# A change to a kernel

A Trainium2 kernel in Tile. Each change is traced through the code before it is run; then its result is given, and at the end why.

## The inputs

From the reference program:

~~~python
kernel_name = 'mk_adj_resnorm_d2_adj_512_c753b2'
def setup_inputs(seed: int = 0):
    np.random.seed(seed)
    _w = jnp.asarray
    def _rec_inputs():
        import jax
        import jax.numpy as jnp
        _gk = jax.random.key(seed)
        x = 7.22e-05 + 1 * jax.random.normal(jax.random.fold_in(_gk, 1), (128, 128, 512), jnp.float32)
        _w = (1.0 + jnp.arange(128, dtype=jnp.float32)) ** -0.5
        _w = _w / _w.mean()
        _pij = jnp.clip(0.03125 * _w[:, None] * _w[None, :], 0.0, 1.0)
        _a = jax.random.uniform(jax.random.fold_in(_gk, 2), (128, 128, 128)) < _pij
        adj = _a.astype(jnp.int32)
        return x, adj
    x, adj = _rec_inputs()
    def _L0_gnn_setup():
        import jax, jax.numpy as jnp
        import numpy as np
        EMBED_DIM = 512
        N_HEADS = 8
        HEAD_DIM = EMBED_DIM // N_HEADS
        NEG_INF = -1000000000.0
        key = jax.random.key(seed)
        ks = jax.random.split(key, 10)
        bs, n_agents = (64, 256)
        inputs = jax.random.normal(ks[0], (bs, n_agents, EMBED_DIM), dtype=jnp.float32)
        adj = jax.random.randint(ks[1], (bs, n_agents, n_agents), 0, 2, dtype=jnp.int32)
        s = 1.0 / np.sqrt(EMBED_DIM)
        Wq = jax.random.normal(ks[2], (EMBED_DIM, EMBED_DIM), dtype=jnp.float32) * s
        Wk = jax.random.normal(ks[3], (EMBED_DIM, EMBED_DIM), dtype=jnp.float32) * s
        Wv = jax.random.normal(ks[4], (EMBED_DIM, EMBED_DIM), dtype=jnp.float32) * s
        Wo = jax.random.normal(ks[5], (EMBED_DIM, EMBED_DIM), dtype=jnp.float32) * s
        bq = jnp.zeros((EMBED_DIM,), jnp.float32)
        bk = jnp.zeros((EMBED_DIM,), jnp.float32)
        bv = jnp.zeros((EMBED_DIM,), jnp.float32)
        bo = jnp.zeros((EMBED_DIM,), jnp.float32)
        return {'inputs': inputs, 'adj': adj, 'Wq': Wq, 'bq': bq, 'Wk': Wk, 'bk': bk, 'Wv': Wv, 'bv': bv, 'Wo': Wo, 'bo': bo}
    _L0_gnn_all = _L0_gnn_setup()
    _L0_gnn_in = {k: v for k, v in _L0_gnn_all.items() if k in ('Wq', 'bq', 'Wk', 'bk', 'Wv', 'bv', 'Wo', 'bo', )}
    del _L0_gnn_all
    def _L1_gnn_setup():
        import jax, jax.numpy as jnp
        import numpy as np
        ALPHA = 0.2
        def _leaky(x):
            return jnp.where(x >= 0, x, ALPHA * x)
        key = jax.random.key(seed)
        k1, k2, k3, k4 = jax.random.split(key, 4)
        B, N, F_in, F_out = (4, 2048, 512, 512)
        h = jax.random.normal(k1, (B, N, F_in), dtype=jnp.float32)
        W = jax.random.normal(k2, (F_in, F_out), dtype=jnp.float32) * 0.05
        a = jax.random.normal(k3, (2 * F_out, 1), dtype=jnp.float32) * 0.05
        adj = jax.random.randint(k4, (B, N, N), 0, 2, dtype=jnp.int32)
        return {'h': h, 'W': W, 'a': a, 'adj': adj}
    _L1_gnn_all = _L1_gnn_setup()
    _L1_gnn_in = {k: v for k, v in _L1_gnn_all.items() if k in ('W', 'a', )}
    del _L1_gnn_all
    return {
        "x": x,
        "adj": adj,
        "L0_gnn_Wq": _L0_gnn_in["Wq"],
        "L0_gnn_bq": _L0_gnn_in["bq"],
        "L0_gnn_Wk": _L0_gnn_in["Wk"],
        "L0_gnn_bk": _L0_gnn_in["bk"],
        "L0_gnn_Wv": _L0_gnn_in["Wv"],
        "L0_gnn_bv": _L0_gnn_in["bv"],
        "L0_gnn_Wo": _L0_gnn_in["Wo"],
        "L0_gnn_bo": _L0_gnn_in["bo"],
        "L1_gnn_W": _L1_gnn_in["W"],
        "L1_gnn_a": _L1_gnn_in["a"],
    }
~~~

## The kernel

This version passes the check below.

~~~python
from contextlib import ExitStack
import concourse.bass as bass
import concourse.tile as tile
from concourse import mybir
from concourse.masks import make_identity
from concourse._compat import with_exitstack
F32 = mybir.dt.float32
BF16 = mybir.dt.bfloat16
I32 = mybir.dt.int32
AF = mybir.ActivationFunctionType
ALU = mybir.AluOpType
AX = mybir.AxisListType
PSUM = bass.MemoryType.PSUM
H = 8
GROUP = 4
EPS = 1e-5
ALPHA = 0.2
BIG = -1e30
@with_exitstack
def kernel_body(
    ctx: ExitStack,
    tc: tile.TileContext,
    x: bass.AP,
    adj: bass.AP,
    Wq: bass.AP,
    bq: bass.AP,
    Wk: bass.AP,
    bk: bass.AP,
    Wv: bass.AP,
    bv: bass.AP,
    Wo: bass.AP,
    bo: bass.AP,
    W1: bass.AP,
    a1: bass.AP,
    out: bass.AP,
):
    nc = tc.nc
    B, P, D = x.shape
    assert P == 128 and B % GROUP == 0 and D == 4 * P
    NC = D // P
    HD = D // H
    HALF = D // 2
    QSCALE = 1.0 / float(HD) ** 0.5
    const = ctx.enter_context(tc.tile_pool(name="const", bufs=1))
    big = ctx.enter_context(tc.tile_pool(name="big", bufs=2))
    work = ctx.enter_context(tc.tile_pool(name="work", bufs=1))
    small = ctx.enter_context(tc.tile_pool(name="small", bufs=3))
    dram = ctx.enter_context(tc.tile_pool(name="dram", bufs=3, space=bass.MemoryType.DRAM))
    ps_mm = ctx.enter_context(tc.tile_pool(name="ps_mm", bufs=5, space=PSUM))
    ps_st = ctx.enter_context(tc.tile_pool(name="ps_st", bufs=1, space=PSUM))
    def psum(name):
        return ps_mm.tile([P, D], F32, name=name, tag="mm")
    ident = const.tile([P, P], F32, name="ident")
    make_identity(nc, ident)
    mhalf = const.tile([P, 1], F32, name="mhalf")
    nc.gpsimd.memset(mhalf, -0.5)
    b_rows = small.tile([2 * NC, P], F32, name="b_rows", tag="e", bufs=1)
    b_cols = const.tile([P, 2, NC], F32, name="b_cols")
    def turn_biases():
        p_b = psum("p_b")
        nc.tensor.transpose(p_b[:, : 2 * NC], b_rows, ident[: 2 * NC, : 2 * NC])
        nc.vector.tensor_scalar_mul(b_cols[:, 0, :], p_b[:, :NC], QSCALE)
        nc.vector.tensor_copy(b_cols[:, 1, :], p_b[:, NC : 2 * NC])
    def load_blocks(w, columns, queue, spread_rows=True, only=None):
        for o, t in enumerate(columns):
            if only not in (None, o):
                continue
            if spread_rows:
                rows = w.rearrange("(q k c i) (o f) -> o q i k c f", q=4, k=2, c=2, o=2)
                for q in range(4):
                    queue.dma_start(t[32 * q : 32 * q + 32, :, :, :HALF], rows[o, q])
            else:
                rows = w.rearrange("(k c p) (o f) -> o k p c f", k=2, c=2, o=2)
                for k in range(2):
                    queue.dma_start(t[:, k, :, :HALF], rows[o, k])
    PLACE = (0, 1, 3, 6, 2, 5, 4)
    def right_blocks(t):
        return [
            lambda: nc.vector.tensor_sub(t[2], t[2], t[0]),
            lambda: nc.vector.tensor_sub(t[5], t[3], t[2]),
            lambda: nc.vector.tensor_sub(t[4], t[5], t[0]),
            lambda: nc.vector.tensor_sub(t[6], t[1], t[5]),
        ]
    def places(w):
        return [w[:, n] for n in range(7)]
    def columns(w):
        return w[:, 0:2], w[:, 2:4]
    wq = const.tile([P, 7, 2, HALF], F32, name="wq")
    wk = const.tile([P, 7, 2, HALF], F32, name="wk")
    wo = const.tile([P, 7, 2, HALF], F32, name="wo")
    w1 = const.tile([P, 7, 2, HALF + 1], F32, name="w1")
    wv = dram.tile([7, P, 2, HALF], F32, name="wv", bufs=1)
    bo_b = const.tile([P, D], F32, name="bo_b")
    def load_wv():
        tiles = [big.tile([P, 2, 2, HALF], F32, name="wv_t", tag="v", bufs=3) for _ in range(3)]
        tiles.append(work.tile([P, 2, 2, HALF], F32, name="wv_t", tag="paT"))
        t = [tiles[n // 2][:, n % 2] for n in range(7)]
        load_blocks(Wv, tiles[:2], nc.sync)
        def write(n):
            return lambda: nc.sync.dma_start(wv[n], t[PLACE[n]])
        ops = right_blocks(t)
        return [write(0)] + ops + [write(n) for n in (4, 5, 1, 6, 3, 2)]
    def load_bias():
        nc.sync.dma_start(bo_b, bo.partition_broadcast(P))
        return [lambda: nc.vector.tensor_sub(bo_b[:, HALF:], bo_b[:, HALF:], bo_b[:, :HALF])]
    def load_w1():
        load_blocks(W1, columns(w1), nc.sync)
        a_b = work.tile([P, 2, D], F32, name="a_b", tag="x1T")
        nc.sync.dma_start(
            a_b.rearrange("p s f -> p (s f)"),
            a1.rearrange("f o -> (f o)").partition_broadcast(P),
        )
        sums = small.tile([P, 2, 2, 2, 2], F32, name="wa", bufs=1)
        def dots(k, o, c):
            def run():
                for s in range(2):
                    scr = work.tile([P, HALF], F32, name="wa_scr", tag="x1S")
                    nc.vector.scalar_tensor_tensor(
                        scr,
                        w1[:, 2 * o + k, c, :HALF],
                        1.0,
                        a_b[:, s, o * HALF : (o + 1) * HALF],
                        op0=ALU.mult,
                        op1=ALU.mult,
                        accum_out=sums[:, s, k, o, c : c + 1],
                    )
            return run
        def last_column(k, o):
            def run():
                for c in range(2):
                    nc.vector.tensor_add(
                        w1[:, 2 * o + k, c, HALF:],
                        sums[:, o, k, 0, c : c + 1],
                        sums[:, o, k, 1, c : c + 1],
                    )
            return run
        every = [(k, o) for k in range(2) for o in range(2)]
        ops = [dots(k, o, c) for k, o in every for c in range(2)]
        return ops + [last_column(k, o) for k, o in every] + right_blocks(places(w1))
    X, XT, XS, Q, K, V, MF, OT, X1T, X1, WH = ({} for _ in range(11))
    def spread(src):
        z = work.tile([P, 4, P], F32, name="xz", bufs=3)
        block = src.rearrange("(a i) (q e) -> q i a e", i=32, q=4)
        for q in range(4):
            nc.sync.dma_start(z[32 * q : 32 * q + 32], block[q])
        return z
    def transpose_blocks(dst, z):
        nc.vector.transpose(
            dst.rearrange("p c (a i) -> p a c i", i=32),
            z.rearrange("p a (c i) -> p a c i", i=32),
        )
    def load_x(b):
        X[b] = spread(x[b])
    def load_residual(b):
        X1[b] = work.tile([P, D], F32, name="x1", bufs=7)
        nc.sync.dma_start(X1[b], x[b])
    def transpose_x(b):
        g, j = divmod(b, GROUP)
        if j == 0:
            XT[g] = big.tile([P, NC, GROUP * P], F32, name="xT")
        transpose_blocks(XT[g][:, :, j * P : (j + 1) * P], X.pop(b))
    def sum_x(g):
        sums = big.tile([P, 3, 2, 2 * P], F32, name="xS")
        XS[g], ops = left_blocks(XT[g], sums)
        return lambda: [op() for op in ops]
    def left_blocks(xT, sums):
        xt = xT.rearrange("p (i c) (h t) -> p i h c t", i=2, h=2)
        a11, a12, a21, a22 = (xt[:, i, h] for h in range(2) for i in range(2))
        ops = [
            lambda: nc.gpsimd.tensor_add(sums[:, 0], a21, a22),
            lambda: nc.gpsimd.tensor_sub(sums[:, 1], sums[:, 0], a11),
            lambda: nc.gpsimd.tensor_sub(sums[:, 2], a11, a21),
            lambda: nc.gpsimd.tensor_sub(a21, a12, sums[:, 1]),
        ]
        return (a11, a12, a21, a22, sums[:, 0], sums[:, 1], sums[:, 2]), ops
    ORDER = (
        ("p1", "t0"),
        ("p5",),
        ("p6", "t2"),
        ("p2", "c11"),
        ("p7", "t3", "c22"),
        ("p4", "c21"),
        ("p3", "c12"),
    )
    def strassen(bank, multiply, read, add):
        p, t = {}, {}
        def product(role, n, start=False):
            def run():
                if start:
                    p[role] = bank(role)
                multiply(p[role], n, start)
            return run
        def copy(name, o):
            def run():
                t[name] = read(name, p["y"], o)
            return run
        def block(h, o, role, name=None):
            return lambda: add(h, o, p[role], t.get(name))
        return {
            "p1": product("y", 0, True),
            "t0": copy("t0", 0),
            "p5": product("w", 4, True),
            "p6": product("y", 5),
            "t2": copy("t2", 1),
            "p2": product("x", 1, True),
            "c11": block(0, 0, "x", "t0"),
            "p7": product("y", 6),
            "t3": copy("t3", 1),
            "c22": block(1, 1, "w", "t3"),
            "p4": product("y", 3),
            "c21": block(1, 0, "y"),
            "p3": product("w", 2),
            "c12": block(0, 1, "w", "t2"),
        }
    def in_order(pieces):
        def step(names):
            return lambda: [pieces[name]() for name in names]
        return [step(names) for names in ORDER]
    def copy_out(dst, p, o, bias):
        if bias is None:
            nc.scalar.copy(dst, p)
            return
        for m in range(2):
            col = bias[:, 2 * o + m : 2 * o + m + 1]
            nc.scalar.activation(dst[:, m, :], p[:, m, :], AF.Identity, bias=col)
    def group_product(g, turn, weight, out, transposed_out, bias=None):
        def bank(role):
            tag = "abc"[("ywx".index(role) - turn) % 3]
            return ps_st.tile([P, 2, 2 * P], F32, name=f"st_{role}", tag=tag)
        def multiply(p, n, start):
            w, xs = weight(n), XS[g][n]
            for m in range(2):
                cols = slice(m * P, (m + 1) * P)
                for kc in range(2):
                    lhs, rhs = xs[:, kc, cols], w[:, kc, :]
                    if transposed_out:
                        lhs, rhs = w[:, kc, cols], xs[:, kc, :]
                    nc.tensor.matmul(
                        p[:, m, :],
                        lhs,
                        rhs,
                        start=start and m == 0 and kc == 0,
                        stop=True,
                        skip_group_check=True,
                    )
        def read(name, p, o):
            t = work.tile([P, 2, 2 * P], F32, name=f"st_{name}")
            copy_out(t, p, o, bias)
            return t
        def add(h, o, p, t):
            if t is None:
                copy_out(out(h, o), p, o, bias)
            else:
                nc.vector.tensor_add(out(h, o), p, t)
        return strassen(bank, multiply, read, add)
    def products(g):
        for h in range(2):
            Q[g, h] = big.tile([P, NC, HALF], F32, name="qT", bufs=4)
            K[g, h] = big.tile([P, NC, HALF], F32, name="kT", bufs=3)
            V[g, h] = big.tile([P, 2, D], F32, name="v", bufs=3)
        def features_first(dst):
            return lambda h, o: dst[g, h][:, 2 * o : 2 * o + 2, :]
        def tokens_first(dst):
            return lambda h, o: dst[g, h][:, :, o * HALF : (o + 1) * HALF]
        ring, todo = {}, [0, 4, 5, 1, 6, 3, 2]
        def fetch():
            if todo:
                n = todo.pop(0)
                ring[n] = work.tile([P, 2, HALF], F32, name="wv_n", bufs=3)
                nc.sync.dma_start(ring[n], wv[n])
        pieces = [
            group_product(g, 3 * g, lambda n: wq[:, PLACE[n]], features_first(Q), True, b_cols[:, 0, :]),
            group_product(g, 3 * g + 1, lambda n: wk[:, PLACE[n]], features_first(K), True),
            group_product(g, 3 * g + 2, ring.pop, tokens_first(V), False),
        ]
        chains = [in_order(chain) for chain in pieces]
        def with_fetch(step, n=1):
            def run():
                step()
                for _ in range(n):
                    fetch()
            return run
        chains[1][0] = with_fetch(chains[1][0], 2)
        chains[2][0] = with_fetch(chains[2][0])
        chains[1][5] = with_fetch(chains[1][5])
        for n in (1, 2, 3):
            chains[2][n] = with_fetch(chains[2][n])
        order = [chains[0][n] for n in ((0, 3, 1, 2, 4) if g == 0 else range(5))]
        if g == 0:
            first = order[0]
            order[0] = lambda: (first(), other_half())
        order += [chains[1][0], *chains[0][5:], *chains[1][1:5]]
        order += [chains[2][0], chains[1][6], chains[1][5], *chains[2][1:5]]
        return order + chains[2][5:], pieces[2], fetch
    def pair_product(xs, w, add, bias=None, home=None, bank=None):
        width = w.shape[-1]
        def multiply(p, n, start):
            start = start and (bias is None or n == 1)
            for kc in range(2):
                nc.tensor.matmul(
                    p[:, :width],
                    xs()[n][:, kc, :],
                    w[:, PLACE[n], kc, :],
                    start=start and kc == 0,
                    stop=True,
                    skip_group_check=True,
                )
        def read_out(name, p, o):
            t = home(name) if home else work.tile([P, HALF + 1], F32, name=f"pr_{name}")
            nc.scalar.copy(t[:, :width], p[:, :width])
            return t[:, :width]
        ready = {}
        def biased(role, half):
            def run():
                ready[role] = psum(f"p_{role}")
                nc.scalar.copy(ready[role][:, :HALF], bias[:, half * HALF : (half + 1) * HALF])
            return run
        def get_bank(role):
            if role in ready:
                return ready.pop(role)
            return bank(role) if bank else psum(f"p_{role}")
        pieces = strassen(
            get_bank,
            multiply,
            read_out,
            lambda h, o, p, t: add(h, o, p[:, :width], t),
        )
        if bias is not None:
            pieces["by"], pieces["bw"] = biased("y", 0), biased("w", 1)
        return pieces
    def load_mask(b):
        MF[b] = small.tile([P, P], I32, name="adj", bufs=2)
        nc.sync.dma_start(MF[b], adj[b])
    def mask_float(b):
        a = MF[b]
        MF[b] = small.tile([P, P], BF16, name="mf", bufs=9)
        nc.scalar.copy(MF[b], a)
    def mask(b):
        nc.vector.tensor_scalar(MF[b], MF[b], 0.0, BIG, ALU.is_le, ALU.mult)
    class Softmax:
        def __init__(self, b, homes=None):
            self.b = b
            self.homes = homes
        def tile(self, name, shape):
            home = self.homes and self.homes.get(name)
            return home(shape) if home else work.tile(shape, F32, name=name)
        def scores(self):
            b = self.b
            q, k = (a[b // GROUP, b % GROUP // 2] for a in (Q, K))
            cols = slice(b % 2 * P, (b % 2 + 1) * P)
            self.lg = [psum(f"lg{r}").rearrange("p (c k) -> p c k", c=NC) for r in range(2)]
            for c in range(NC):
                for r in range(2):
                    rows = slice(r * HD, (r + 1) * HD)
                    nc.tensor.matmul(
                        self.lg[r][:, c, :],
                        q[rows, c, cols],
                        k[rows, c, cols],
                        start=c == 0,
                        stop=True,
                        skip_group_check=True,
                    )
        def add(self, r):
            if r == 0:
                self.pa = self.tile("pa", [P, 4, H, 32])
            by_head = self.pa.rearrange("p b h k -> p h b k")
            mf = MF[self.b].rearrange("p (b k) -> p b k", b=4)
            nc.vector.tensor_add(
                by_head[:, r * NC : (r + 1) * NC],
                self.lg[r].rearrange("p c (b k) -> p c b k", b=4),
                mf.unsqueeze(1).to_broadcast([P, NC, 4, 32]),
            )
        def reduce(self):
            by_head = self.pa.rearrange("p b h k -> p h b k")
            self.nmax = small.tile([P, H], F32, name="nmax", bufs=4)
            nc.vector.tensor_reduce(self.nmax, by_head, AX.XY, ALU.max, negate=True)
            self.sums = small.tile([P, H], F32, name="sums", bufs=4)
            self.rs = small.tile([P, H], F32, name="rs", bufs=4)
        def maxima(self):
            self.add(0)
            self.add(1)
            self.reduce()
        def exp(self, *heads):
            for h in heads:
                nc.scalar.activation(
                    self.pa[:, :, h, :],
                    self.pa[:, :, h, :],
                    AF.Exp,
                    bias=self.nmax[:, h : h + 1],
                    accum_out=self.sums[:, h : h + 1],
                )
        def reciprocals(self, half):
            heads = slice(half * NC, (half + 1) * NC)
            nc.vector.reciprocal(self.rs[:, heads], self.sums[:, heads])
        def divide(self, *heads):
            for h in heads:
                nc.scalar.activation(
                    self.pa[:, :, h, :], self.pa[:, :, h, :], AF.Copy, scale=self.rs[:, h : h + 1]
                )
        def store(self):
            self.d = dram.tile([P, 4, H * 32], F32, name="pa_dram")
            nc.sync.dma_start(self.d, self.pa.rearrange("p b h k -> p b (h k)"))
        def fetch(self):
            self.paz = self.tile("paz", [P, 4, H * 32])
            block = self.d.rearrange("(a i) b e -> b i a e", i=32)
            for k in range(4):
                nc.sync.dma_start(self.paz[32 * k : 32 * k + 32], block[k])
        def spread(self):
            self.store()
            self.fetch()
        def transpose(self):
            self.paT = self.tile("paT", [P, H, P])
            nc.vector.transpose(
                self.paT.rearrange("p h (a i) -> p a h i", i=32),
                self.paz.rearrange("p a (h k) -> p a h k", k=32),
            )
        def attend(self):
            b = self.b
            v = V[b // GROUP, b % GROUP // 2][:, b % 2, :]
            self.oT = psum("p_oT").rearrange("p (c q) -> p c q", c=NC)
            for c in range(NC):
                for r in range(2):
                    h = 2 * c + r
                    nc.tensor.matmul(
                        self.oT[r * HD : (r + 1) * HD, c, :],
                        v[:, h * HD : (h + 1) * HD],
                        self.paT[:, r * NC + c, :],
                        start=c == 0,
                        stop=True,
                        skip_group_check=True,
                    )
        def copy(self):
            pair, h = divmod(self.b, 2)
            if h == 0:
                OT[pair] = self.tile("oT", [P, NC, 2 * P])
            for c in range(NC):
                nc.scalar.activation(
                    OT[pair][:, c, h * P : (h + 1) * P],
                    self.oT[:, c, :],
                    AF.Identity,
                    bias=b_cols[:, 1, c : c + 1],
                )
        def sum(self, *which):
            for n in which:
                pair_blocks(OT, self.b // 2, "oS")[1][n]()
    sum_homes = {}
    def pair_blocks(T, pair, name):
        if not isinstance(T[pair], tuple):
            home = sum_homes.get((name, pair))
            shape = [P, 3, 2, P]
            T[pair] = left_blocks(T[pair], home(shape) if home else work.tile(shape, F32, name=name))
        return T[pair]
    class Norm:
        def __init__(self, src, on_scalar=False):
            self.src, self.on_scalar = src, on_scalar
        def stats(self):
            st = small.tile([P, 6], F32, name="st", bufs=4)
            nc.vector.bn_stats(st, self.src)
            self.mv = small.tile([P, 2], F32, name="mv", bufs=4)
            nc.vector.bn_aggr(self.mv, st)
        def rstd(self):
            ve = small.tile([P, 1], F32, name="ve", bufs=4)
            nc.gpsimd.tensor_scalar_add(ve, self.mv[:, 1:2], EPS)
            self.r = small.tile([P, 1], F32, name="rstd", bufs=4)
            nc.gpsimd.tensor_tensor(self.r, ve, mhalf, ALU.pow)
            if self.on_scalar:
                minus = small.tile([P, 1], F32, name="minus", bufs=4)
                nc.gpsimd.tensor_scalar_mul(minus, self.mv[:, 0:1], -1.0)
                self.shift = small.tile([P, 1], F32, name="shift", bufs=4)
                nc.gpsimd.tensor_tensor(self.shift, minus, self.r, ALU.mult)
        def apply(self):
            if self.on_scalar:
                nc.scalar.activation(
                    self.src, self.src, AF.Identity, bias=self.shift, scale=self.r
                )
                return
            nc.vector.tensor_scalar(
                self.src, self.src, self.mv[:, 0:1], self.r, ALU.subtract, ALU.mult
            )
    class LayerZero:
        def __init__(self, pair, homes=None, on_scalar=False):
            self.pair = pair
            self.on_scalar = on_scalar
            self.homes = homes or {}
            self.y = self.norms = None
            self.d = {}
            pieces = pair_product(lambda: pair_blocks(OT, pair, "oS")[0], wo, self.add, bo_b)
            for name, piece in pieces.items():
                setattr(self, name, piece)
        def residual(self, h, src, o=None):
            dst = X1[2 * self.pair + h]
            if o is not None:
                dst = dst[:, o * HALF : (o + 1) * HALF]
            nc.vector.scalar_tensor_tensor(dst, src, 0.0, dst, op0=ALU.max, op1=ALU.add)
        def add(self, h, o, p, t):
            if h == 0:
                if o == 0:
                    home = self.homes.get("y")
                    self.y = home([P, D]) if home else work.tile([P, D], F32, name="y")
                nc.vector.tensor_add(self.y[:, o * HALF : (o + 1) * HALF], p, t)
                if o == 1:
                    self.residual(0, self.y)
            elif o == 1:
                nc.vector.tensor_add(t, p, t)
                self.residual(1, t, 1)
            else:
                self.residual(1, p, 0)
        def stats(self, h):
            self.norms = self.norms or [
                Norm(X1[2 * self.pair + n], self.on_scalar) for n in range(2)
            ]
            self.norms[h].stats()
        def rstd(self, h):
            self.norms[h].rstd()
        def apply(self, h):
            self.norms[h].apply()
        def store(self, h):
            self.d[h] = dram.tile([P, D], F32, name="x1_dram", bufs=4)
            nc.sync.dma_start(self.d[h], X1[2 * self.pair + h])
        def fetch(self, h):
            X[2 * self.pair + h, 1] = spread(self.d[h])
        def transpose(self, h):
            if self.pair not in X1T:
                home = self.homes.get("x1T")
                X1T[self.pair] = (
                    home([P, NC, 2 * P]) if home else work.tile([P, NC, 2 * P], F32, name="x1T")
                )
            dst = X1T[self.pair][:, :, h * P : (h + 1) * P]
            transpose_blocks(dst, X.pop((2 * self.pair + h, 1)))
        def sum(self, *which):
            for n in which:
                pair_blocks(X1T, self.pair, "x1S")[1][n]()
        def steps(self):
            steps = in_order(vars(self))
            p4, p3 = steps[5:]
            def with_norm_1():
                p4()
                self.stats(1)
                self.rstd(1)
            def with_norm_0():
                p3()
                self.stats(0)
                self.rstd(0)
                self.apply(1)
                self.store(1)
                later.append(self)
            return steps[:5] + [with_norm_1, with_norm_0]
        def go_back(self):
            self.apply(0)
            self.store(0)
            self.fetch(1)
            self.fetch(0)
    class LayerOne:
        def __init__(self, pair, home=None, bank=None):
            def add(h, o, p, t):
                b = 2 * pair + h
                if b not in WH:
                    WH[b] = work.tile([P, 2, HALF + 1], F32, name="wh", bufs=4)
                dst = WH[b][:, o, :]
                if t is None:
                    nc.scalar.copy(dst, p)
                else:
                    nc.vector.tensor_add(dst, p, t)
            pieces = pair_product(lambda: pair_blocks(X1T, pair, "x1S")[0], w1, add, home=home, bank=bank)
            for name, piece in pieces.items():
                setattr(self, name, piece)
        def steps(self):
            return in_order(vars(self))
    class Edge:
        def __init__(self, b, homes=None, on_scalar=False):
            self.b = b
            self.homes = homes or {}
            self.on_scalar = on_scalar
        def tile(self, name, shape, pool, bufs):
            home = self.homes.get(name)
            return home(shape) if home else pool.tile(shape, F32, name=name, bufs=bufs)
        def sender(self):
            self.s = WH[self.b][:, :, HALF : HALF + 1]
            self.e = self.tile("e", [P, P], small, 1)
            nc.scalar.activation(self.e, MF.pop(self.b), AF.Identity, bias=self.s[:, 0, :])
        def turn(self):
            self.p = psum("p_e")[:, :P]
            nc.tensor.transpose(self.p, self.e, ident)
        def add(self):
            nc.scalar.activation(self.e, self.p, AF.Identity, bias=self.s[:, 1, :])
        def maxima(self):
            e = self.e
            self.att = self.tile("att", [P, P], small, 2)
            nc.vector.scalar_tensor_tensor(self.att, e, ALPHA, e, op0=ALU.mult, op1=ALU.max)
            self.nmax = small.tile([P, 1], F32, name="nmax1", bufs=4)
            nc.vector.tensor_reduce(self.nmax, self.att, AX.X, ALU.max, negate=True)
        def exp(self):
            self.total = small.tile([P, 1], F32, name="total", bufs=4)
            nc.scalar.activation(self.att, self.att, AF.Exp, bias=self.nmax, accum_out=self.total)
        def divide(self):
            rt = small.tile([P, 1], F32, name="rt", bufs=4)
            nc.vector.reciprocal(rt, self.total)
            nc.vector.tensor_scalar(self.att, self.att, rt, None, ALU.mult)
        def product(self):
            self.ph = psum("p_h")
            wh = WH.pop(self.b)[:, :, :HALF]
            nc.tensor.matmul(
                self.ph.rearrange("p (o f) -> p o f", o=2), self.att, wh, start=True, stop=True
            )
        def copy(self):
            self.z = self.tile("z", [P, D], work, 1)
            nc.scalar.copy(self.z, self.ph)
        def residual(self):
            z = self.z
            nc.vector.scalar_tensor_tensor(z, z, ALPHA, z, op0=ALU.mult, op1=ALU.max)
            nc.vector.tensor_add(z, z, X1.pop(self.b))
        def stats(self):
            self.norm = Norm(self.z, self.on_scalar)
            self.norm.stats()
        def rstd(self):
            self.norm.rstd()
        def apply(self):
            self.norm.apply()
        def store(self):
            nc.sync.dma_start(out[self.b], self.z)
    def on(b):
        return 0 <= b < B
    engines = {
        mybir.EngineType.PE,
        mybir.EngineType.DVE,
        mybir.EngineType.Activation,
        mybir.EngineType.SP,
        mybir.EngineType.Pool,
    }
    ctx.enter_context(tc.manual_schedule(engines=engines))
    class Nothing:
        def __getattr__(self, name):
            return lambda *args: None
    none = Nothing()
    group_steps = []
    later = []
    sums = []
    def x1_sums():
        while sums:
            sums.pop().sum(0, 1, 2, 3)
    zero = {}
    chores = []
    sm = fin = edge = coming = none
    def x_turns(t):
        if t < 0:
            return {-3: (), -2: (4,), -1: (5, 6, 7)}[t]
        return [b for b in [(), (t + 7, t + 8), (t + 8,), (t + 8,)][t % GROUP] if on(b)]
    x_rows = [work.tile([P, 2, D], F32, name="x_rows", tag=tag) for tag in ("pa", "paz")]
    for b in range(2):
        nc.sync.dma_start(x_rows[0][:, b, :], x[b])
    nc.sync.dma_start(b_rows[:NC, :], bq.rearrange("(c p) -> c p", p=P))
    nc.sync.dma_start(b_rows[NC:, :], bv.rearrange("(c p) -> c p", p=P))
    load_blocks(Wq, columns(wq), nc.scalar, only=0)
    for b in range(2):
        nc.scalar.dma_start(x_rows[1][:, b, :], x[2 + b])
    load_blocks(Wq, columns(wq), nc.sync, only=1)
    load_blocks(Wk, columns(wk), nc.sync)
    XT[0] = big.tile([P, NC, GROUP * P], F32, name="xT")
    def order_features(b):
        rows = x_rows[b // 2][:, b % 2, :]
        turned = work.tile([P, D], F32, name="x_turned", tag="xz", bufs=3)
        nc.vector.tensor_copy(
            turned.rearrange("p (c q i) -> p c q i", q=4, c=4),
            rows.rearrange("p (q c i) -> p c q i", q=4, c=4),
        )
        return turned
    def transpose_rows(b, turned, copy):
        p = psum("p_x").rearrange("p (c k) -> p c k", c=NC)
        for c in range(NC):
            nc.tensor.transpose(p[:, c, :], turned[:, c * P : (c + 1) * P], ident)
        copy(XT[0][:, :, b * P : (b + 1) * P], p)
    def scale(n):
        nc.vector.tensor_scalar_mul(wq[:, n], wq[:, n], QSCALE)
    wq_sums = right_blocks(places(wq))
    turned = [order_features(b) for b in range(2)]
    transpose_rows(0, turned[0], nc.vector.tensor_copy)
    transpose_rows(1, turned[1], nc.scalar.copy)
    turn_biases()
    scale(0)
    scale(1)
    add_x = sum_x(0)
    def other_half():
        for b in (2, 3):
            transpose_rows(b, order_features(b), nc.scalar.copy)
        scale(2)
        wq_sums[0]()
        add_x()
        scale(3)
        for op in wq_sums[1:]:
            op()
    chores += right_blocks(places(wk)) + load_wv()
    END = B - GROUP
    for t in range(-3, END):
        pair_steps = []
        if t % GROUP == 1 and on(t + 3):
            group_steps, v_pieces, fetch_v = products((t + 3) // GROUP)
        if t % 2 == 1 and on(t - 3):
            pair_steps = zero[(t - 3) // 2] = LayerZero((t - 3) // 2)
            pair_steps = pair_steps.steps()
        if t % 2 == 0 and on(t - 6):
            pair_steps = LayerOne((t - 6) // 2).steps()
        def group(n=1):
            for _ in range(min(n, len(group_steps))):
                group_steps.pop(0)()
            for _ in range(min(3 * n if t == -3 else n, len(chores))):
                chores.pop(0)()
        def pair(n=1):
            for _ in range(min(n, len(pair_steps))):
                pair_steps.pop(0)()
        if on(t + 1):
            load_mask(t + 1)
        if t == -1:
            load_blocks(Wo, columns(wo), nc.sync, spread_rows=False)
            late_chores = right_blocks(places(wo)) + load_bias()
        if t == 1:
            late_chores = load_w1()
        if t in (0, 2):
            chores += late_chores
        last, sm = sm, Softmax(t) if on(t) else none
        sm.scores()
        if t % 2 == 1 and on(t - 3):
            zero[(t - 3) // 2].by()
            zero[(t - 3) // 2].bw()
        while later:
            later.pop(0).go_back()
        if t < 3:
            sm.maxima()
            group(2)
            if on(t - 2):
                load_residual(t - 2)
            if t == 0 and on(GROUP):
                sum_x(1)()
            sm.exp(0, 1, 2, 3)
            last.transpose()
            group()
            sm.reciprocals(0)
            sm.exp(4, 5, 6, 7)
            sm.reciprocals(1)
            sm.divide(0, 1, 2)
            group()
            last.attend()
            sm.divide(3, 4)
            last.copy()
            if t % 2 == 0 and t > 0:
                last.sum(0, 1, 2, 3)
            sm.divide(5, 6, 7)
            if on(t + 1):
                mask_float(t + 1)
        else:
            sm.maxima()
            group()
            edge = coming
            edge.turn()
            edge.add()
            fin.residual()
            if on(t - 2):
                load_residual(t - 2)
            edge.maxima()
            fin.stats()
            fin.rstd()
            x1_sums()
            if t % GROUP == 0 and on(t + GROUP):
                sum_x(t // GROUP + 1)()
            pair()
            sm.exp(0, 1, 2, 3)
            edge.exp()
            pair()
            sm.exp(4, 5)
            last.transpose()
            group()
            sm.reciprocals(0)
            pair()
            sm.exp(6)
            fin.apply()
            fin.store()
            sm.exp(7)
            edge.divide()
            pair()
            sm.reciprocals(1)
            sm.divide(0, 1, 2, 3)
            group()
            sm.divide(4, 5)
            pair()
            sm.divide(6, 7)
            if on(t + 1):
                mask_float(t + 1)
            group()
        sm.spread()
        for b in x_turns(t):
            transpose_x(b)
        for b in x_turns(t + 1):
            load_x(b)
        if on(t + 1):
            mask(t + 1)
        pair(2)
        if t % 2 == 0 and on(t - 4):
            layer = zero.pop((t - 4) // 2)
            layer.transpose(0)
            layer.transpose(1)
            sums.append(layer)
        group(21 if t % GROUP == 0 else 1)
        coming = Edge(t - 6) if on(t - 6) and t + 1 < END else none
        coming.sender()
        fin = edge
        fin.product()
        fin.copy()
        if t >= 3:
            last.attend()
            last.copy()
            if t % 2 == 0:
                last.sum(0, 1, 2, 3)
        if t == END - 1 or t < 3:
            x1_sums()
    def block(w, n, count=1):
        def home(shape):
            flat = w[:, n : n + count].rearrange("p n c f -> p (n c f)")
            size = 1
            for length in shape[1:]:
                size *= length
            flat = flat[:, :size]
            if len(shape) == 2:
                return flat
            names = "abc"[: len(shape) - 1]
            sizes = dict(zip(names[1:], shape[2:]))
            return flat.rearrange(f"p ({' '.join(names)}) -> p {' '.join(names)}", **sizes)
        return home
    def part(w, n, k):
        return lambda shape: w[:, n].rearrange("p c f -> p (c f)")[:, k * P : (k + 1) * P]
    def spare(tag, bufs):
        return lambda shape: big.tile(shape, F32, name="spare", tag=tag, bufs=bufs)
    def sum_home(name):
        return work.tile([P, HALF + 1], F32, name=f"pr_{name}", tag=f"st_{name}")
    def wk_home(name):
        return block(wk, ("t0", "t2", "t3").index(name))([P, HALF + 1])
    def end_bank(role):
        return ps_st.tile([P, D], F32, name=f"p_{role}", tag="abc"["ywx".index(role)])
    class Load:
        def __init__(self, b):
            self.b = b
        def x(self):
            load_residual(self.b)
        def adj(self):
            load_mask(self.b)
        def cast(self):
            mask_float(self.b)
        def mask(self):
            mask(self.b)
    class Pieces:
        def __init__(self, pieces):
            for name, piece in pieces.items():
                setattr(self, name, piece)
    homes = [
        {"oT": spare("kT", 3)},
        {"pa": spare("xT", 2), "paz": spare("xS", 2), "paT": spare("qT", 4)},
        {},
        {"pa": spare("xT", 2), "paz": spare("xS", 2), "paT": spare("qT", 4)},
    ]
    fin.on_scalar = True
    jobs = {"sl": sm, "el": fin, "v": Pieces(v_pieces)}
    jobs["v"].fetch = fetch_v
    for n in range(4):
        jobs[f"s{n}"] = Softmax(END + n, homes[n])
    jobs["al"] = later.pop()
    for n in range(3):
        extra = {"x1T": block(wq, 0, 2), "y": block(wk, 4)} if n == 1 else {}
        jobs[f"a{n}"] = LayerZero(END // 2 - 1 + n, extra, on_scalar=True)
    jobs["al"].homes = {"x1T": block(wq, 0, 2)}
    sum_homes["oS", END // 2] = spare("kT", 3)
    for pair in (END // 2 - 2, END // 2):
        sum_homes["x1S", pair] = block(wq, 2, 2)
    for n in range(5):
        home = sum_home if n % 2 else wk_home
        jobs[f"b{n}"] = LayerOne(
            END // 2 - 3 + n, home=home, bank=end_bank if n else None
        )
    z_homes = [None, block(wq, 4), block(wq, 5), block(wq, 6)]
    for n in range(11):
        jobs[f"e{n}"] = Edge(
            END - 7 + n,
            {"z": z_homes[n % 4], "e": part(wk, 6, n % 4), "att": part(wk, 5, n % 4)},
            on_scalar=True,
        )
    for n in range(6):
        jobs[f"x{n}"] = jobs[f"m{n - 2}"] = Load(END - 2 + n)
    PLAN = """
        v.p5 x0.x el.residual m1.adj s0.scores m2.adj v.fetch al.apply.0 x1.x b0.p1
        sl.transpose al.fetch.1 v.p6 b0.t0 s0.add.0 m1.cast s0.add.1 m3.adj al.store.0
        s1.scores s0.reduce v.t2 v.fetch v.p2 m1.mask s0.exp.4.5 s1.add.0 s1.add.1 s0.exp.6.7
        al.fetch.0 s1.reduce b0.p6 s0.exp.0.1 b0.p5 s0.exp.2.3 v.c11 v.fetch s1.exp.4.5 v.p7
        s0.reciprocals.1 s0.reciprocals.0 el.stats s0.divide.2.3 al.transpose.1 s0.divide.4.5
        el.rstd b0.p2 b0.t2 al.transpose.0 s0.divide.0.1 b0.p7 al.sum.0 b0.c11 s0.divide.6.7
        b1.p1 al.sum.1 s1.exp.6.7 s0.store al.sum.2 b0.t3 s1.reciprocals.1 s1.exp.0.1 b0.p4
        b0.c22 al.sum.3 s1.divide.4.5 b0.p3 b0.c21 s0.fetch s1.divide.6.7 s2.scores b0.c12 v.t3
        e0.sender e0.turn s1.exp.2.3 v.c22 v.p4 m2.cast s1.reciprocals.0 e0.add m2.mask s2.add.0
        s1.divide.2.3 v.p3 s2.add.1 s1.divide.0.1 b1.t0 s2.reduce s1.store v.c21 b1.p6 el.apply
        v.c12 s2.exp.2.3 el.store s3.scores e0.maxima s2.exp.6.7 s1.fetch sl.attend e0.exp
        s2.exp.4.5 e0.divide e1.sender e1.turn b1.p5 s0.transpose sl.copy e0.product m3.cast
        s2.reciprocals.1 sl.sum.0 e1.add m3.mask b1.p2 s3.add.0 s2.divide.6.7 sl.sum.1
        s1.transpose s2.divide.4.5 a0.by a0.p1 sl.sum.2 b1.t2 e0.copy sl.sum.3 b1.p7 b1.c11 a0.t0
        s3.add.1 s2.exp.0.1 a0.p6 s3.reduce b1.t3 s0.attend a0.t2 e0.residual s3.exp.0.1 a0.p7
        s3.exp.6.7 a0.bw a0.p5 b1.c22 x2.x a0.t3 s2.reciprocals.0 e1.maxima s3.exp.2.3 a0.p4
        s2.divide.0.1 a0.c22 b1.p3 e1.exp s3.reciprocals.0 s2.divide.2.3 a0.c21 a0.p3 e1.divide
        s3.divide.0.1 s2.store a0.stats.1 e1.product s3.divide.2.3 b1.c12 a0.rstd.1 s3.exp.4.5
        s1.attend e0.stats e1.copy e3.sender e3.turn s3.reciprocals.1 e0.rstd b1.p4 s0.copy e1.residual
        s2.fetch s1.copy a0.p2 e1.stats x3.x s3.divide.6.7 a0.c11 s1.sum.0 a0.c12 s3.divide.4.5
        s1.sum.1 e3.add s3.store a0.stats.0 s1.sum.2 e0.apply a1.by a1.p1 b1.c21 e1.rstd e0.store
        e3.maxima a0.apply.1 e2.sender e2.turn a1.p2 a1.t0 a0.store.1 s2.transpose e3.exp a0.rstd.0 a1.p6
        e2.add s3.fetch e1.apply e2.maxima a1.bw a1.p5 s1.sum.3 a1.t2 a0.apply.0 e3.divide a1.p7
        e1.store e2.exp a1.c11 a0.fetch.1 s2.attend e2.divide a1.t3 a1.c22 a1.p4 s2.copy
        a0.store.0 s3.transpose a1.p3 a1.c21 a1.stats.1 s3.attend a0.transpose.1 a0.fetch.0
        a1.rstd.1 e3.product s3.copy a1.c12 e2.product e3.copy a1.stats.0 s3.sum.0 a2.p2
        a1.apply.1 s3.sum.1 e3.residual e2.copy a1.store.1 a2.bw a2.p5 s3.sum.2 a0.transpose.0 a2.by a2.p1
        a1.rstd.0 x5.x e2.residual b2.p1 a2.t0 a0.sum.0 a1.apply.0 a1.fetch.1 a2.p6 a2.c11
        s3.sum.3 b2.t0 e2.stats b2.p5 a0.sum.1 a2.t2 e3.stats x4.x a0.sum.2 a2.p7 a1.store.0
        a0.sum.3 b2.p6 a2.t3 e2.rstd a2.c22 a2.p4 b2.t2 a1.transpose.1 a2.p3 e3.rstd e2.apply
        a1.fetch.0 a2.c21 b2.p7 a2.stats.1 e3.apply e4.sender e4.turn a2.c12 a2.rstd.1 b2.p2 e2.store
        b2.t3 e3.store e4.add b2.p4 a2.stats.0 a2.apply.1 b2.c22 a2.rstd.0 b2.c21 a2.store.1
        b2.c11 b2.p3 a1.transpose.0 e6.sender e6.turn e4.maxima a2.apply.0 a1.sum.0 b3.p1 e6.add
        a2.store.0 a1.sum.1 b2.c12 b3.p2 e4.exp e6.maxima b3.t0 a2.fetch.1 a1.sum.2 e5.sender e5.turn
        b3.p6 e4.divide a1.sum.3 e5.add e6.exp e5.maxima e4.product b3.t2 a2.fetch.0 e6.divide
        e5.exp b3.p7 b3.c11 e4.copy e5.divide e6.product b3.t3 e4.residual b3.p5 e6.copy
        e4.stats e5.product a2.transpose.0 e4.rstd b3.p4 e5.copy a2.transpose.1 b4.p2 b3.c22
        b3.c21 a2.sum.0 e4.apply e6.residual b4.p1 a2.sum.1 e4.store b3.p3 a2.sum.2 b4.t0
        e6.stats a2.sum.3 b4.p6 b3.c12 e6.rstd b4.c11 b4.p5 b4.t2 e5.residual b4.p7 e6.apply
        e5.stats e8.sender e8.turn e6.store e7.sender e7.turn b4.t3 e8.add b4.p4 b4.c22 e5.rstd e7.add e8.maxima
        b4.p3 b4.c21 e7.maxima e8.exp e10.sender e10.turn e5.apply b4.c12 e7.exp e5.store e8.divide
        e9.sender e9.turn e10.add e7.divide e8.product e9.add e10.maxima e7.product e8.copy e9.maxima
        e10.exp e7.copy e8.residual e9.exp e8.stats e10.divide e8.rstd e9.divide e10.product
        e7.residual e9.product e8.apply e10.copy e8.store e7.stats e9.copy e10.residual e7.rstd
        e10.stats e7.apply e9.residual e7.store e10.rstd e9.stats e10.apply e10.store e9.rstd
        e9.apply e9.store
    """
    for piece in PLAN.split():
        name, method, *numbers = piece.split(".")
        getattr(jobs[name], method)(*map(int, numbers))
_INS = [
    "x",
    "adj",
    "L0_gnn_Wq",
    "L0_gnn_bq",
    "L0_gnn_Wk",
    "L0_gnn_bk",
    "L0_gnn_Wv",
    "L0_gnn_bv",
    "L0_gnn_Wo",
    "L0_gnn_bo",
    "L1_gnn_W",
    "L1_gnn_a",
]
def kernel(**inputs):
    import numpy as _np
    import concourse.bacc as _bacc
    from concourse.bass_utils import run_bass_kernel_spmd as _run
    nc = _bacc.Bacc("TRN2", target_bir_lowering=False, num_devices=1)
    arrays, args = {}, []
    for name in _INS:
        a = _np.ascontiguousarray(inputs[name])
        arrays[f"in_{name}_dram"] = a
        args.append(
            nc.dram_tensor(
                f"in_{name}_dram", a.shape, mybir.dt.from_np(a.dtype), kind="ExternalInput"
            ).ap()
        )
    shape = tuple(inputs["x"].shape)
    args.append(nc.dram_tensor("out_0_dram", shape, F32, kind="ExternalOutput").ap())
    with tile.TileContext(nc) as tc:
        kernel_body(tc, *args)
    r = _run(nc, [arrays], core_ids=[0])
    return r.results[0]["out_0_dram"]
~~~

## The check

Each version is built for the chip and then run in the instruction-level simulator with its race detector on. The run must end, and the outputs must be finite and agree with the reference within bounds. A version can fail by a data race, a semaphore race, a deadlock, NaN or inf, wrong values, a read of memory that it has not written, or a refusal by the build. The simulator fills memory that was never written with NaN and refuses most reads of bytes that still belong to an earlier tile. Tile gives a tile its slot at its first write; tiles of one tag take their slots in the order in which the code first writes them, while other ready work may be reordered; a deadlock over slots is found when the kernel is built.

## Change 1, to the kernel above

~~~diff
--- before.py
+++ after.py
@@ -105,11 +105,10 @@
         return [lambda: nc.vector.tensor_sub(bo_b[:, HALF:], bo_b[:, HALF:], bo_b[:, :HALF])]
     def load_w1():
         load_blocks(W1, columns(w1), nc.sync)
-        a_b = work.tile([P, 2, D], F32, name="a_b", tag="x1T")
-        nc.sync.dma_start(
-            a_b.rearrange("p s f -> p (s f)"),
-            a1.rearrange("f o -> (f o)").partition_broadcast(P),
-        )
+        a_b = [work.tile([P, D], F32, name="a_b", tag="wh", bufs=4) for _ in range(2)]
+        for s in range(2):
+            half = a1[s * D : (s + 1) * D].rearrange("f o -> (f o)")
+            nc.sync.dma_start(a_b[s], half.partition_broadcast(P))
         sums = small.tile([P, 2, 2, 2, 2], F32, name="wa", bufs=1)
         def dots(k, o, c):
             def run():
@@ -119,7 +118,7 @@
                         scr,
                         w1[:, 2 * o + k, c, :HALF],
                         1.0,
-                        a_b[:, s, o * HALF : (o + 1) * HALF],
+                        a_b[s][:, o * HALF : (o + 1) * HALF],
                         op0=ALU.mult,
                         op1=ALU.mult,
                         accum_out=sums[:, s, k, o, c : c + 1],
@@ -635,6 +634,11 @@
     group_steps = []
     later = []
     sums = []
+    def turn_x1(t):
+        layer = zero.pop((t - 4) // 2)
+        layer.transpose(0)
+        layer.transpose(1)
+        sums.append(layer)
     def x1_sums():
         while sums:
             sums.pop().sum(0, 1, 2, 3)
@@ -690,10 +694,13 @@
             op()
     chores += right_blocks(places(wk)) + load_wv()
     END = B - GROUP
+    first_homes = {"pa": lambda shape: work.tile(shape, F32, name="pa", tag="x1T")}
     for t in range(-3, END):
         pair_steps = []
         if t % GROUP == 1 and on(t + 3):
+            rest = group_steps
             group_steps, v_pieces, fetch_v = products((t + 3) // GROUP)
+            group_steps = rest + group_steps
         if t % 2 == 1 and on(t - 3):
             pair_steps = zero[(t - 3) // 2] = LayerZero((t - 3) // 2)
             pair_steps = pair_steps.steps()
@@ -702,28 +709,35 @@
         def group(n=1):
             for _ in range(min(n, len(group_steps))):
                 group_steps.pop(0)()
-            for _ in range(min(3 * n if t == -3 else n, len(chores))):
+            for _ in range(min((3 if t == -3 else 2 if t >= 3 else 1) * n, len(chores))):
                 chores.pop(0)()
         def pair(n=1):
             for _ in range(min(n, len(pair_steps))):
                 pair_steps.pop(0)()
         if on(t + 1):
             load_mask(t + 1)
-        if t == -1:
+        if t == 0:
             load_blocks(Wo, columns(wo), nc.sync, spread_rows=False)
             late_chores = right_blocks(places(wo)) + load_bias()
-        if t == 1:
+        if t == 2:
             late_chores = load_w1()
-        if t in (0, 2):
+        if t in (1, 3):
             chores += late_chores
-        last, sm = sm, Softmax(t) if on(t) else none
+        last, sm = sm, Softmax(t, first_homes if t in (1, 3) else None) if on(t) else none
         sm.scores()
         if t % 2 == 1 and on(t - 3):
             zero[(t - 3) // 2].by()
             zero[(t - 3) // 2].bw()
+        if t == 4:
+            sm.maxima()
+            group()
+        if t == 5:
+            group(2)
         while later:
             later.pop(0).go_back()
         if t < 3:
+            if t == 1:
+                group(2)
             sm.maxima()
             group(2)
             if on(t - 2):
@@ -738,17 +752,17 @@
             sm.reciprocals(1)
             sm.divide(0, 1, 2)
             group()
-            last.attend()
             sm.divide(3, 4)
-            last.copy()
-            if t % 2 == 0 and t > 0:
-                last.sum(0, 1, 2, 3)
             sm.divide(5, 6, 7)
             if on(t + 1):
                 mask_float(t + 1)
         else:
-            sm.maxima()
-            group()
+            if t != 4:
+                sm.maxima()
+                group()
+            if t == 5:
+                turn_x1(4)
+                x1_sums()
             edge = coming
             edge.turn()
             edge.add()
@@ -762,7 +776,10 @@
             if t % GROUP == 0 and on(t + GROUP):
                 sum_x(t // GROUP + 1)()
             pair()
-            sm.exp(0, 1, 2, 3)
+            sm.exp(0, 1)
+            if t == 4:
+                group()
+            sm.exp(2, 3)
             edge.exp()
             pair()
             sm.exp(4, 5)
@@ -793,24 +810,19 @@
         if on(t + 1):
             mask(t + 1)
         pair(2)
-        if t % 2 == 0 and on(t - 4):
-            layer = zero.pop((t - 4) // 2)
-            layer.transpose(0)
-            layer.transpose(1)
-            sums.append(layer)
-        group(21 if t % GROUP == 0 else 1)
+        if t % 2 == 0 and on(t - 6):
+            turn_x1(t)
+        if t not in (0, 4):
+            group(21 if t % GROUP == 0 else 1)
         coming = Edge(t - 6) if on(t - 6) and t + 1 < END else none
         coming.sender()
         fin = edge
         fin.product()
         fin.copy()
-        if t >= 3:
-            last.attend()
-            last.copy()
-            if t % 2 == 0:
-                last.sum(0, 1, 2, 3)
-        if t == END - 1 or t < 3:
-            x1_sums()
+        last.attend()
+        last.copy()
+        if t % 2 == 0:
+            last.sum(0, 1, 2, 3)
     def block(w, n, count=1):
         def home(shape):
             flat = w[:, n : n + count].rearrange("p n c f -> p (n c f)")
~~~

### Trace

1. The hunks, in the diff's order.
   - `load_w1`: `a_b` becomes two [P, 512] tiles on tag "wh" (bufs 4) instead of one [P, 2, 512] on "x1T", filled by two DMAs from slices of `a1`.
   - `dots` indexes `a_b[s]`.
   - New `turn_x1(t)` pops a layer, transposes both halves and appends to `sums`.
   - `first_homes` puts `pa` on tag "x1T" for t = 1 and 3.
   - `group_steps = rest + group_steps` carries leftover steps.
   - Chores run 2 per group step from t = 3. The `Wo` load moves from -1 to 0, the `W1` load from 1 to 2, and their chores from 0, 2 to 1, 3.
   - t = 4 and 5 get early `maxima`/`group` calls, and t = 1 an early `group(2)`.
   - `attend`/`copy`/`sum` for t < 3 move to the end of the trip.
   - X1 of pair 0 turns at t = 5 instead of t = 4. The closing `group` is skipped at t = 0 and 4. The last `x1_sums()` is removed.

2. Slices of `a1`. It has shape (1024, 1), so `a1[s * D : (s + 1) * D]` is [512, 1] and becomes [512]. Each lands in one tile, and `a_b[s][:, o * HALF : ...]` reads the elements that `a_b[:, s, ...]` read. A tile is 2048 B beside 2056 B for `wh`, and `pa` is 4096 B, equal to `x1T`. No tag grows.

3. Are V's steps complete before `attend`? `products` returns 21 steps: indices 0–14 finish Q and K, and 15–20 finish V. Trips -3, -2 and -1 take 5 each, 15 in all. At t = 0 the calls 2+1+1 reach 19, leaving chain 2's ("p4","c21") and ("p3","c12"). At t = 1 `rest` holds those two, ahead of 21 new ones, and the new `group(2)` runs them. `last.attend()` for b = 0 is now at the end of t = 1. V[0] is whole by then.

4. Group 1. Trip 1 has 23 steps and takes 2+2+1+1+1 = 7, leaving 16. Trip 2 takes 5, leaving 11. Trip 3 takes 5, leaving 6, so 15 of group 1 are done when `scores` for b = 4 runs at t = 4. That is exactly the end of K. Trip 4 takes five (early, after `exp(0, 1)`, and three later), leaving 1. At t = 5 `group(2)` runs that one plus the first of group 2, before `attend` of b = 4 at that trip's end.

5. Group 2. Trip 5 starts with 22 and takes 7, leaving 15; trips 6 and 7 leave 5. At t = 8, 16 steps of group 2 are done and 15 finish Q and K. `group(21)` then drains the list, so `rest` is empty at t = 9 and at each later product call. At t = 121–123 the usual 15 run, as PLAN expects when it starts at `v.p5` with its own `v.fetch`.

6. Slots of the operands. XT[2] is first written at the end of t = 1, over XT[0]; group 0's last matmuls come earlier in t = 1. XT[3] at the end of t = 5 needs XT[1], whose last use is in that trip's `group(2)`. V[1,1] (index 18) is written at t = 4 over V[0,0], last read by `attend` of b = 1 at t = 2. V[2,0] at t = 8 needs V[0,1], last read at t = 4. K[2,1] at t = 7 needs K[1,0], last read at t = 5. The ring "wv_n" and banks "abc" see the same step sequence as before, since `rest` is prepended. All releases precede.

7. Closures: the leftover steps hold their own `ring`, `todo` and `XS[g]`. A second `products` call rebinds only outer names, so `ring.pop(3)` and `ring.pop(2)` still find group 0's tiles.

8. Chores. `Wo`: 5 chores appended at t = 1, where 7 group units drain them; `by`, `bw` and `wo` are read at t = 3. `W1`: 16 chores at t = 3. Five units times 2 run 10 (8 dots, 2 columns), and t = 4 runs the last 6 in three units. `LayerOne(0)` reads `w1` at t = 6.

9. Could `wa_scr` on tag "x1S" meet X1S of pair 0? The sums now come at t = 5, while the last dot is in t = 3. The two `a_b` slots are likewise free long before WH[0] at t = 6.

10. Tag "x1T", one slot: `pa` of b = 1 lives from `maxima` to `store` in t = 1, `pa` of b = 3 within t = 3, and X1T[0] starts at t = 5. X1T[1] follows at the end of t = 6, after all seven `LayerOne(0)` steps (five `pair()` and `pair(2)`). `homes.get` returns None for other names, so `paz`, `paT` and `oT` keep their tags.

11. Does delayed `turn_x1(4)` starve tag "xz" (3 slots)? x 11 is transposed at t = 3, so all are free. `go_back` at t = 4 fills two. At the trip's end `load_x(12)` takes the third, and `load_x(13)` must wait for pair 0's transposes at t = 5. That holds the sync queue across `load_mask(6)`. Which work precedes `turn_x1(4)` on Vector? `mask(5)` uses adj 5, loaded at the start of t = 4. `maxima` of b = 5 uses scores from Q[1,0] and K[1,0]. The group steps there are V's last one, whose block was already fetched, and chain 0 steps, which fetch nothing. The paz fetch of b = 4 was issued before `load_x(12)`. Nothing that Vector, PE, Scalar or Pool does before the transposes needs a DMA queued after `load_x(13)`. Both layer fetches were issued earlier too, so the queue is released. From t = 6 the old sequence holds.

12. PSUM "mm", five banks. t = 5 opens lg0, lg1, y and w; the x bank is fifth, and p_oT follows lg0's reads in `maxima`. At t = 1 and 2 p_oT merely moves later in the trip. The Trainium skill calls for a guard by bank between engines; each of these tiles is a whole bank whose dependencies are tracked.

13. The moved `attend`/`copy`: OT[0] is written at the ends of t = 1 and 2 and summed at t = 2, and `LayerZero(0)` reads it at t = 3. `copy` of b = 2 rewrites the single "oT" slot after `pair(2)` in t = 3. paT of b is read at the end of t = b + 1, before the next transpose. The removed end `x1_sums()` had nothing to flush: at t < 3 the list is empty, and the entry of t = 122 is flushed inside t = 123.

14. At t = 4 `maxima` moves ahead of `go_back` and writes `pa` of b = 4. The "pa" slot last held b = 2, stored at t = 2. `zero.pop(0)` at t = 5 finds the layer made at t = 3, and t = 6 pops key 1, made at t = 5. Keys match on every even trip after.

15. The riskiest new access is the fourth "xz" tile, `load_x(13)`, whose slot now comes free only in the next trip. It closes because `turn_x1(4)` depends only on transfers queued before it. Counts for V, K, `w1` and the shared tags all close, so the forecast is a pass.

Verdict before the run: it passes the check (chance of passing: 88 in 100).

### Result

The version passed the check. It also gave the right result on a Trainium2 chip.

## Why change 1 passed

A near version deadlocked:

~~~text
DeadlockException: Deadlock detected!
Tile xz_977 (needed by I-978, InstDMACopy from kernel.py::144) is waiting for a slot of tag 'xz' (without tag= or offset=, a tile's tag is its name) of pool 'work' (bufs=3); all of that tag's slots are held by xz_894, xz_899, xz_972.
If the tiles on a line above must be live at the same time, raise bufs= for their tag or give some of them another tag.
  line 975, in kernel: with tile.TileContext(nc) as tc:
~~~

From that version to this one:

~~~diff
--- before.py
+++ after.py
@@ -635,4 +635,9 @@
     later = []
     sums = []
+    def turn_x1(t):
+        layer = zero.pop((t - 4) // 2)
+        layer.transpose(0)
+        layer.transpose(1)
+        sums.append(layer)
     def x1_sums():
         while sums:
@@ -756,4 +761,7 @@
                 sm.maxima()
                 group()
+            if t == 5:
+                turn_x1(4)
+                x1_sums()
             edge = coming
             edge.turn()
@@ -803,11 +811,6 @@
             mask(t + 1)
         pair(2)
-        if t == 5 or t % 2 == 0 and on(t - 6):
-            layer = zero.pop((t - 4) // 2)
-            layer.transpose(0)
-            layer.transpose(1)
-            sums.append(layer)
-            if t == 5:
-                x1_sums()
+        if t % 2 == 0 and on(t - 6):
+            turn_x1(t)
         if t not in (0, 4):
             group(21 if t % GROUP == 0 else 1)
~~~

The tightest place is tag `xz`, three slots. In trip 4 `go_back` fetches both halves of pair 0, `load_x(12)` takes the third slot, and `load_x(13)` holds the sync queue until one is freed. The message fits: `xz_977` waits while `xz_894`, `xz_899` and `xz_972` hold the slots; likely the two fetches and x 12, in that order.

In the near version, the transposes of pair 0 and `transpose_x(12)` stood at the end of trip 5. Ahead of them on Vector stands the fifth `pair()`, which runs `p7` with `c22`: `self.residual(1, t, 1)` reads `X1[3]`. That tile is filled by `load_residual(t - 2)` in trip 5, queued on sync behind `load_x(13)`. So x 13 waits for a transpose, the transpose for the residual, and the residual for a load behind x 13. The message does not name this far side; it follows from the code.

`if t == 5:` with `turn_x1(4)` now precedes `edge.turn()` and every `pair()` of that trip. Vector's earlier work needs only transfers queued before `load_x(13)`, so two slots come free and the queue moves. The deciding rule, from the message and code: under `manual_schedule`, a blocked load must not stand ahead on its queue of data needed before its slot is released.

The trace in hindsight. The forecast was right. Step 11 decided it: it found that x 13 lacks a slot, that the sync queue is held, and that the work before `turn_x1(4)` needs no later transfer. Recounted: 19 steps done after trip 0, 16, 11, 6 and 1 left after trips 1 to 4, 15 after trip 5; 16 W1 chores as 10 and 6. Step 11 named only `load_mask(6)` as held; it did not name `load_residual(3)`, whose reader closes the near version's cycle. The result settles the doubts on `xz`, the carried `rest` steps, and the shared tags "wh" and "x1T". No step rested on left-out lines.

To carry over. When a change delays the reader that frees a slot, list the loads queued behind the one waiting for it, and check that no instruction ahead of that reader, on its own engine or on an engine whose work it waits for, needs one of them.
